# A change to a kernel

A Trainium2 kernel in raw Bass for eight cores. Each change is traced through the code before it is run; then its result is given, and at the end why.

## The inputs

From the reference program:

~~~python
kernel_name = 'mk_sandwich_d1_jaxref_2048_b9e46c'
def setup_inputs(seed: int = 0):
    np.random.seed(seed)
    _w = jnp.asarray
    def _L0_attn_setup():
        import jax, jax.numpy as jnp
        import numpy as np
        B, N, E, H = (1, 4096, 2048, 16)
        D = E // H
        DEGREE = 4
        LN_EPS = 1e-05
        ROPE_BASE = 10000.0
        def rope_cos_sin(n, d):
            inv_freq = 1.0 / ROPE_BASE ** (jnp.arange(0, d, 2, dtype=jnp.float32) / d)
            t = jnp.arange(n, dtype=jnp.float32)[:, None] * inv_freq[None, :]
            return (jnp.cos(t), jnp.sin(t))
        def apply_rope(x, cos, sin):
            x1, x2 = jnp.split(x, 2, axis=-1)
            c = cos[None, :, None, :]
            s = sin[None, :, None, :]
            return jnp.concatenate([x1 * c - x2 * s, x1 * s + x2 * c], axis=-1)
        def layernorm(x, scale, bias, eps=LN_EPS):
            m = jnp.mean(x, axis=-1, keepdims=True)
            v = jnp.var(x, axis=-1, keepdims=True)
            return (x - m) * jax.lax.rsqrt(v + eps) * scale + bias
        def polynomial_attention(q, k, v, degree, is_causal):
            a = jnp.einsum('bhnd,bhmd->bhnm', q, k) ** degree
            if is_causal:
                a = jnp.tril(a)
            denom = jnp.sum(a, axis=-1, keepdims=True)
            return jnp.einsum('bhnm,bhmd->bhnd', a / denom, v)
        key = jax.random.key(seed)
        k0, k1, k2 = jax.random.split(key, 3)
        x = jax.random.normal(k0, (B, N, E), dtype=jnp.float32)
        w_qkv = jax.random.normal(k1, (E, 3 * E), dtype=jnp.float32) * (1.0 / np.sqrt(E))
        w_out = jax.random.normal(k2, (E, E), dtype=jnp.float32) * (1.0 / np.sqrt(E))
        ln_scale = jnp.ones((D,), dtype=jnp.float32)
        ln_bias = jnp.zeros((D,), dtype=jnp.float32)
        return {'x': x, 'w_qkv': w_qkv, 'w_out': w_out, 'ln_scale': ln_scale, 'ln_bias': ln_bias}
    _L0_attn_in = _L0_attn_setup()
    def _L0_ffn_setup():
        import jax, jax.numpy as jnp
        import numpy as np
        def binarize_weight(w):
            alpha = jnp.mean(jnp.abs(w), axis=tuple(range(1, w.ndim)), keepdims=True)
            bw = jnp.where(w >= 0, 1.0, -1.0) * alpha
            return jax.lax.stop_gradient(bw - w) + w
        key = jax.random.key(seed)
        k1, k2, k3 = jax.random.split(key, 3)
        in_features, out_features = (2048, 2048)
        x = jax.random.normal(k1, (8, 2048, in_features), dtype=jnp.float32)
        std = np.sqrt(2.0 / out_features).astype(np.float32)
        weight = jax.random.normal(k2, (out_features, in_features), dtype=jnp.float32) * std
        bias = jax.random.normal(k3, (out_features,), dtype=jnp.float32) * 0.01
        return {'x': x, 'weight': weight, 'bias': bias}
    _L0_ffn_in = _L0_ffn_setup()
    _d = {
        "L0_attn_x": _L0_attn_in["x"],
        "L0_attn_w_qkv": _L0_attn_in["w_qkv"],
        "L0_attn_w_out": _L0_attn_in["w_out"],
        "L0_attn_ln_scale": _L0_attn_in["ln_scale"],
        "L0_attn_ln_bias": _L0_attn_in["ln_bias"],
        "L0_ffn_weight": _L0_ffn_in["weight"],
        "L0_ffn_bias": _L0_ffn_in["bias"],
    }
    _x0 = _d["L0_attn_x"]
    _d["L0_attn_x"] = jax.random.normal(jax.random.fold_in(jax.random.key(seed), 1), (8, 2048, 2048), dtype=_x0.dtype)
    del _x0
    return _d
~~~

## The kernel

This version passes the check below. Parts that the changes do not touch are left out, as marked.

~~~python
import contextlib
import numpy as np
import ml_dtypes
import concourse.bass as bass
import concourse.mybir as mybir
from concourse.ap import AP
from concourse.bass_utils import run_bass_kernel_spmd
F32 = mybir.dt.float32
BF16 = mybir.dt.bfloat16
FP8 = mybir.dt.float8e4
AOT = mybir.AluOpType
ACTF = mybir.ActivationFunctionType
AX = mybir.AxisListType
N = 2048
E = 2048
H = 16
D = 128
MC = 16
KC = 16
NB = 4
EPS = 1e-5
LAG = 4
BLAG = 2
SHIFT = 3
def host_consts():
    inv = 1.0 / (10000.0 ** (np.arange(0, D, 2, dtype=np.float32) / D))
    t = np.arange(N, dtype=np.float32)[:, None] * inv[None, :]
    cos = np.cos(t).astype(np.float32)
    sin = np.sin(t).astype(np.float32)
    return {
        "ctab": np.ascontiguousarray(
            np.concatenate([cos, cos], 1).astype(ml_dtypes.bfloat16)),
        "stab": np.ascontiguousarray(
            np.concatenate([-sin, sin], 1).astype(ml_dtypes.bfloat16)),
        "tri": np.triu(np.ones((128, 128), np.float32)).astype(ml_dtypes.bfloat16),
    }
class Seen:
    def __init__(self, eng):
        self.eng = eng
        self.top = {}
    def wait_ge(self, sem, value):
        if value > self.top.get(sem.name, 0):
            self.eng.wait_ge(sem, value)
            self.top[sem.name] = value
def unit(h, i, j):
    return h * 40 + 2 * i * (i + 1) + j
def attention_steps(h):
    for i in range(NB):
        nj = 4 * i + 4
        for j in range(nj):
            yield ("s", h, i, j)
        yield ("end", h, i, nj)
    yield ("spill", h, 0, 0)
def projection_steps(h):
    for m in range(MC):
        yield ("qkv", h, m, 0)
    yield ("stats", h, 0, 0)
    for m in range(MC):
        yield ("norm", h, m, 0)
    yield ("final", h, 0, 0)
def steps():
    yield ("wload", 0, 0, 0)
    yield ("wload", 1, 0, 0)
    for h in range(H + 1):
        uq = list(projection_steps(h)) if h < H else []
        ua = list(attention_steps(h - 1)) if h >= 1 else []
        ia = 0
        for iq, one in enumerate(uq):
            yield one
            want = int(round((iq + 1 - SHIFT) * len(ua) / max(1, len(uq) - SHIFT)))
            while ia < min(max(0, want), len(ua)):
                yield ua[ia]
                ia += 1
        while ia < len(ua):
            yield ua[ia]
            ia += 1
        if h + 2 < H:
            yield ("wload", h + 2, 0, 0)
        if h == 0:
            yield ("fwload", 0, 0, 0)
        elif h < H:
            yield ("fwsign", h - 1, 0, 0)
            yield ("fwload", h, 0, 0)
        else:
            yield ("fwsign", H - 1, 0, 0)
        if h == H - 1:
            yield ("wout", 0, 0, 0)
def build_nc():
    nc = bass.Bass("TRN2", target_bir_lowering=False)
    xh = nc.dram_tensor("xb", [N, E], F32, kind="ExternalInput")
    wqkv = nc.dram_tensor("wqkv", [E, 3 * E], F32, kind="ExternalInput")
    wout = nc.dram_tensor("wout", [E, E], F32, kind="ExternalInput")
    gam = nc.dram_tensor("gam", [D], F32, kind="ExternalInput")
    bet = nc.dram_tensor("bet", [D], F32, kind="ExternalInput")
    fwt = nc.dram_tensor("fwt", [E, E], F32, kind="ExternalInput")
    fb = nc.dram_tensor("fb", [E], F32, kind="ExternalInput")
    ctabh = nc.dram_tensor("ctab", [N, D], BF16, kind="ExternalInput")
    stabh = nc.dram_tensor("stab", [N, D], BF16, kind="ExternalInput")
    trih = nc.dram_tensor("tri", [128, 128], BF16, kind="ExternalInput")
    out_h = nc.dram_tensor("out", [N, E], F32, kind="ExternalOutput")
    attn_h = nc.dram_tensor("attn_sc", [MC, 128, H, 128], BF16, kind="Internal")
    sgn_h = nc.dram_tensor("sgn_sc", [E, E], FP8, kind="Internal")
    with contextlib.ExitStack() as top:
        TE = top.enter_context
        def sem(name):
            return TE(nc.semaphore(name))
        LNXT = TE(nc.sbuf_tensor("LNXT", [128, KC * N], BF16))
        GAM = TE(nc.sbuf_tensor("GAM", [128, 1], F32))
        BET = TE(nc.sbuf_tensor("BET", [128, 1], F32))
        CP = TE(nc.sbuf_tensor("CP", [128, 8], F32))
        ACC = TE(nc.sbuf_tensor("ACC", [128, E], F32))
        ONE = TE(nc.sbuf_tensor("ONE", [128, 128], F32))
        C_ZERO, C_I128, C_I2048, C_EPS, C_TWO, C_ONE = 0, 1, 2, 3, 4, 5
        def cp(col):
            return CP[:, col:col + 1]
        with contextlib.ExitStack() as sA:
            TA = sA.enter_context
            CT = TA(nc.sbuf_tensor("CT", [128, MC * 128], BF16))
            ST = TA(nc.sbuf_tensor("ST", [128, MC * 128], BF16))
            TRI = TA(nc.sbuf_tensor("TRI", [128, 128], BF16))
            DEN = [TA(nc.sbuf_tensor(f"DEN{i}", [128, 16], F32)) for i in range(2)]
            RINV = [TA(nc.sbuf_tensor(f"RINV{i}", [128, 16], F32)) for i in range(2)]
            OUTH = [TA(nc.sbuf_tensor(f"OUTH{i}", [128, N], BF16)) for i in range(2)]
            AFM = [TA(nc.sbuf_tensor(f"AFM{i}", [128, N], BF16)) for i in range(2)]
            XB = [TA(nc.sbuf_tensor(f"XB{i}", [128, E], F32)) for i in range(2)]
            LNC = [TA(nc.sbuf_tensor(f"LNC{i}", [128, E], BF16)) for i in range(2)]
            XS = TA(nc.sbuf_tensor("XS", [128, 8], F32))
            WH = [TA(nc.sbuf_tensor(f"WH{i}", [128, KC * 384], BF16)) for i in range(2)]
            QR = TA(nc.sbuf_tensor("QR", [128, MC * 256], F32))
            T1 = [TA(nc.sbuf_tensor(f"T1{i}", [128, 256], F32)) for i in range(2)]
            T2 = [TA(nc.sbuf_tensor(f"T2{i}", [128, 256], F32)) for i in range(2)]
            SUMS = TA(nc.sbuf_tensor("SUMS", [128, 32], F32))
            SS = TA(nc.sbuf_tensor("SS", [128, 32], F32))
            MEANS = TA(nc.sbuf_tensor("MEANS", [128, 32], F32))
            RQ = TA(nc.sbuf_tensor("RQ", [128, 32], F32))
            SMA = TA(nc.sbuf_tensor("SMA", [128, 32], F32))
            SMB = TA(nc.sbuf_tensor("SMB", [128, 32], F32))
            QN = TA(nc.sbuf_tensor("QN", [128, MC * 256], BF16))
            P4S = [TA(nc.sbuf_tensor(f"P4S{i}", [128, 128], F32)) for i in range(4)]
            QFM = [TA(nc.sbuf_tensor(f"QFM{i}", [128, N], BF16)) for i in range(2)]
            KFM = [TA(nc.sbuf_tensor(f"KFM{i}", [128, N], BF16)) for i in range(2)]
            VPAD = [TA(nc.sbuf_tensor(f"VPAD{i}", [128, MC * 129], BF16))
                    for i in range(2)]
            S4B = [TA(nc.sbuf_tensor(f"S4B{i}", [128, 512], BF16)) for i in range(6)]
            PQ = [TA(nc.psum_tensor(f"PQ{i}", [128, 512], F32)) for i in range(2)]
            PS = [TA(nc.psum_tensor(f"PS{i}", [128, 512], F32)) for i in range(4)]
            PV = [TA(nc.psum_tensor(f"PV{i}", [128, 512], F32)) for i in range(2)]
# ... lines 148 to 153 left out
        with contextlib.ExitStack() as sB:
            TB = sB.enter_context
            SW = TB(nc.sbuf_tensor("SW", [128, KC * E], FP8))
            X = [TB(nc.sbuf_tensor(f"X{i}", [128, E], F32)) for i in range(5)]
            Y = TB(nc.sbuf_tensor("Y", [128, E], F32))
            ALPHB = TB(nc.sbuf_tensor("ALPHB", [128, E], F32))
            JUNK = TB(nc.sbuf_tensor("JUNK", [128, E], BF16))
            LN2C = [TB(nc.sbuf_tensor(f"LN2C{i}", [128, E], BF16)) for i in range(2)]
            L2F = [TB(nc.sbuf_tensor(f"L2F{i}", [128, E], BF16)) for i in range(3)]
            AT = [TB(nc.sbuf_tensor(f"AT{i}", [128, H * 128], BF16)) for i in range(3)]
            BST = TB(nc.sbuf_tensor("BST", [128, 24], F32))
            OST = TB(nc.sbuf_tensor("OST", [128, 24], F32))
            BM = [TB(nc.sbuf_tensor(f"BM{i}", [128, 8], F32)) for i in range(5)]
            OM = [TB(nc.sbuf_tensor(f"OM{i}", [128, 8], F32)) for i in range(2)]
            CM = [TB(nc.sbuf_tensor(f"CM{i}", [128, 8], F32)) for i in range(2)]
            PB = TB(nc.psum_tensor("PB", [128, E], F32))
            PC = TB(nc.psum_tensor("PC", [128, E], F32))
        d_gam, d_bet, d_bias = sem("d_gam"), sem("d_bet"), sem("d_bias")
# ... lines 172 to 177 left out
        d_ct, d_st, d_tri = sem("d_ct"), sem("d_st"), sem("d_tri")
        d_x = [sem(f"d_x{i}") for i in range(2)]
        d_xt = [sem(f"d_xt{i}") for i in range(2)]
        d_w = [[sem(f"d_w{i}_{k}") for k in range(3)] for i in range(2)]
        d_qk = [sem(f"d_qk{k}") for k in range(2)]
        d_at = [sem(f"d_at{i}") for i in range(2)]
        d_as = [sem(f"d_as{i}") for i in range(2)]
        d_fw = [sem(f"d_fw{i}") for i in range(2)]
        d_fs = [sem(f"d_fs{i}") for i in range(2)]
        consts, ones = sem("consts"), sem("ones")
        xst, xsd, lnc = sem("xst"), sem("xsd"), sem("lnc")
        pq, t1s, t2s, vp, qr = sem("pq"), sem("t1s"), sem("t2s"), sem("vp"), sem("qr")
        sq, hst, hsd, qn, qf = sem("sq"), sem("hst"), sem("hsd"), sem("qn"), sem("qf")
        ps, s2, s4, tri, pvd = sem("ps"), sem("s2"), sem("s4"), sem("tri"), sem("pvd")
        den, lnd, rin, oh = sem("den"), sem("lnd"), sem("rin"), sem("oh")
# ... lines 193 to 200 left out
        def stage_a_over(w):
            w.wait_ge(pvd, 640)
            w.wait_ge(oh, 256)
            w.wait_ge(ala, 16)
            w.wait_ge(d_as[0], 128)
            w.wait_ge(d_as[1], 128)
            w.wait_ge(d_fs[0], 128)
            w.wait_ge(d_fs[1], 128)
        def row_steps():
            for c in range(MC + BLAG):
                if c < MC:
                    yield ("proj", c)
                if c >= BLAG:
                    yield ("ffn", c - BLAG)
        def ln_smalls_v(w, v, S, b0, stp, base, dev, nth, ready):
            for s, value in ready:
                w.wait_ge(s, value)
            v.tensor_scalar(S[:, b0 + 2:b0 + 3], S[:, b0:b0 + 1], cp(C_I2048), None,
                            AOT.mult, AOT.bypass).then_inc(stp, 1)
            v.tensor_scalar(S[:, b0 + 3:b0 + 4], S[:, b0 + 1:b0 + 2], cp(C_I2048), None,
                            AOT.mult, AOT.bypass).then_inc(stp, 1)
            w.wait_ge(stp, base + 1)
            v.tensor_tensor(S[:, b0 + 4:b0 + 5], S[:, b0 + 2:b0 + 3],
                            S[:, b0 + 2:b0 + 3], AOT.mult).then_inc(stp, 1)
            w.wait_ge(stp, base + 3)
            v.tensor_tensor(S[:, b0 + 4:b0 + 5], S[:, b0 + 3:b0 + 4],
                            S[:, b0 + 4:b0 + 5], AOT.subtract).then_inc(stp, 1)
            w.wait_ge(dev, nth + 1)
            v.reciprocal(S[:, b0 + 6:b0 + 7], S[:, b0 + 5:b0 + 6]).then_inc(stp, 1)
            w.wait_ge(stp, base + 5)
        def ln_root_s(w, s, S, b0, stp, base, dev):
            w.wait_ge(stp, base + 4)
            s.activation(S[:, b0 + 5:b0 + 6], S[:, b0 + 4:b0 + 5], ACTF.Sqrt,
                         bias=cp(C_EPS)).then_inc(dev, 1)
        def pv_unit_t(w, t, h, i, j):
            u = unit(h, i, j)
            par = h % 2
            r = j - 4 * i
            s0 = 128 * max(0, r)
            w.wait_ge(s4, u + 1)
            if r >= 0:
                w.wait_ge(tri, 16 * h + 4 * i + r + 1)
            w.wait_ge(vp, 16 * (h + 1))
            w.wait_ge(ones, 2)
            if j == 0:
                w.wait_ge(oh, 16 * h + 4 * i)
            for sub in range(max(0, r), 4):
                bank, off = sub // 2, 256 * (sub % 2)
                mm = t.matmul(PV[bank][:, off:off + 129],
                              S4B[u % 6][:, 128 * sub - s0:128 * sub - s0 + 128],
                              VPAD[par][:, j * 129:j * 129 + 129],
                              start=(j == 0 and sub % 2 == 0),
                              stop=(j == 4 * i + sub and sub % 2 == 1))
                if sub == 3:
                    mm.then_inc(pvd, 1)
        def tensor_program(t):
            w = Seen(t)
            for kind, h, a, b in steps():
                if kind == "qkv":
                    par, m, n = h % 2, a, h * 16 + a
                    w.wait_ge(d_xt[m % 2], 16 * (m // 2 + 1))
                    for k in range(3):
                        w.wait_ge(d_w[par][k], 16 * (h // 2 + 1))
                    w.wait_ge(vp, n - 1)
                    for kc in range(KC):
# ... lines 266 to 270 left out
                    mm.then_inc(pq, 1)
                elif kind == "s":
                    i, j = a, b
                    par, u = h % 2, unit(h, i, j)
                    s0 = 128 * max(0, j - 4 * i)
                    w.wait_ge(qf, 2 * (h + 1))
                    w.wait_ge(s2, u - 3)
                    t.matmul(PS[u % 4][:, 0:512 - s0],
# ... lines 279 to 281 left out
                    if j >= LAG:
                        pv_unit_t(w, t, h, i, j - LAG)
                elif kind == "end":
                    for j in range(max(0, b - LAG), b):
                        pv_unit_t(w, t, h, a, j)
# ... lines 287 to 317 left out
        def wc_plane(kc):
            return XB0B[:, 0:E] if kc % 2 == 0 else XB1B[:, E:2 * E]
        def bits_plane(kc):
            return XB0U[:, 0:E] if kc % 2 == 0 else XB1U[:, E:2 * E]
        def sg_plane(kc):
            return XB0E[:, 2 * E + (kc % 2) * E:2 * E + (kc % 2 + 1) * E]
        def vector_program(v):
# ... lines 325 to 335 left out
            for c in range(MC):
# ... lines 337 to 341 left out
                ln_smalls_v(w, v, XS, 0, xst, 7 * c + 2, xsd, c, [(xst, 7 * c + 2)])
                w.wait_ge(d_xt[b], 16 * (c // 2))
                v.tensor_scalar(LNC[b][:], XB[b][:], XS[:, 2:3], XS[:, 6:7],
                                AOT.subtract, AOT.mult).then_inc(lnc, 1)
            w.wait_ge(d_ct, 16)
            w.wait_ge(d_st, 16)
            w.wait_ge(d_tri, 16)
            w.wait_ge(ones, 4)
            for kind, h, a, bb in steps():
                par = h % 2
                if kind == "qkv":
# ... lines 353 to 358 left out
                    v.tensor_tensor(T2[b][:],
                                    AP(PQ[b], 64, [[512, 128], [128, 2], [-64, 2], [1, 64]]),
                                    AP(ST, m * 128, [[MC * 128, 128], [0, 2], [1, 128]]),
                                    AOT.mult).then_inc(t2s, 1)
                    w.wait_ge(pvd, 40 * (h - 1))
                    v.tensor_copy(VPAD[par][:, m * 129:m * 129 + 128],
                                  PQ[b][:, 256:384]).then_inc(vp, 1)
                    w.wait_ge(t1s, n + 1)
                    w.wait_ge(t2s, n + 1)
                    for k in range(2):
                        col = 2 * m + k
                        o = m * 256 + k * 128
                        v.scalar_tensor_tensor(
                            QR[:, o:o + 128], T1[b][:, k * 128:(k + 1) * 128], cp(C_ZERO),
                            T2[b][:, k * 128:(k + 1) * 128], AOT.add, AOT.add,
                            accum_out=SUMS[:, col:col + 1]).then_inc(qr, 1)
                elif kind == "stats":
                    w.wait_ge(qr, 32 * (h + 1))
                    v.tensor_scalar(MEANS[:], SUMS[:], cp(C_I128), None, AOT.mult,
                                    AOT.bypass).then_inc(hst, 1)
                    w.wait_ge(sq, 32 * (h + 1))
                    v.tensor_scalar(SMA[:], SS[:], cp(C_I128), None, AOT.mult,
                                    AOT.bypass).then_inc(hst, 1)
                    w.wait_ge(hst, 5 * h + 1)
                    v.tensor_tensor(SMB[:], MEANS[:], MEANS[:], AOT.mult).then_inc(hst, 1)
                    w.wait_ge(hst, 5 * h + 3)
                    v.tensor_tensor(SMA[:], SMA[:], SMB[:], AOT.subtract).then_inc(hst, 1)
                    w.wait_ge(hsd, h + 1)
                    v.reciprocal(RQ[:], SMB[:]).then_inc(hst, 1)
                elif kind == "norm":
                    m = a
                    w.wait_ge(hst, 5 * h + 5)
                    for k in range(2):
# ... lines 392 to 394 left out
                        v.tensor_scalar(
                            QN[:, k * N + m * 128:k * N + m * 128 + 128],
                            QR[:, o:o + 128], MEANS[:, col:col + 1], RQ[:, col:col + 1],
                            AOT.subtract, AOT.mult).then_inc(qn, 1)
                elif kind == "s" and bb - 4 * a >= 0:
                    u = unit(h, a, bb)
                    w.wait_ge(s4, u + 1)
                    v.tensor_tensor(S4B[u % 6][:, 0:128], S4B[u % 6][:, 0:128], TRI[:],
                                    AOT.mult).then_inc(tri, 1)
                elif kind == "end":
                    i = a
                    w.wait_ge(pvd, unit(h, i, bb - 1) + 1)
                    for sub in range(4):
                        bank, off = sub // 2, 256 * (sub % 2)
                        v.tensor_copy(DEN[par][:, i * 4 + sub:i * 4 + sub + 1],
                                      PV[bank][:, off + 128:off + 129]).then_inc(den, 1)
                    w.wait_ge(rin, 4 * h + i + 1)
                    w.wait_ge(d_at[par], 16 * (h // 2))
                    for sub in range(4):
                        blk = i * 4 + sub
                        bank, off = sub // 2, 256 * (sub % 2)
                        v.tensor_scalar(OUTH[par][:, blk * 128:(blk + 1) * 128],
                                        PV[bank][:, off:off + 128],
                                        RINV[par][:, blk:blk + 1], None,
                                        AOT.mult, AOT.bypass).then_inc(oh, 1)
                elif kind == "fwsign":
                    kc = h
# ... lines 422 to 504 left out
        def scalar_program(s):
# ... lines 506 to 509 left out
            w.wait_ge(d_gam, 16)
            w.wait_ge(d_bet, 16)
            for kind, h, a, bb in steps():
                par = h % 2
                if kind == "qkv":
                    m, n = a, h * 16 + a
                    w.wait_ge(hst, 5 * h)
                    for k in range(2):
                        col = 2 * m + k
                        o = m * 256 + k * 128
                        w.wait_ge(qr, 2 * n + k + 1)
                        w.wait_ge(sq, 2 * n + k - 3)
                        s.activation(P4S[col % 4][:], QR[:, o:o + 128], ACTF.Square,
                                     accum_out=SS[:, col:col + 1]).then_inc(sq, 1)
                elif kind == "stats":
                    w.wait_ge(hst, 5 * h + 4)
                    s.activation(SMB[:], SMA[:], ACTF.Sqrt, bias=cp(C_EPS)).then_inc(hsd, 1)
                elif kind == "final":
                    for k, fm in ((0, QFM), (1, KFM)):
                        w.wait_ge(d_qk[k], 16 * (h + 1))
                        s.activation(fm[par][:], fm[par][:], ACTF.Identity, bias=BET[:],
                                     scale=GAM[:]).then_inc(qf, 1)
                elif kind == "s":
                    i, j = a, bb
                    u = unit(h, i, j)
                    nj = 512 - 128 * max(0, j - 4 * i)
                    w.wait_ge(ps, u + 1)
                    s.activation(S2B[u % 4][:, 0:nj], PS[u % 4][:, 0:nj],
                                 ACTF.Square).then_inc(s2, 1)
                    w.wait_ge(s2, u + 1)
                    w.wait_ge(pvd, u - 5)
                    s.activation(S4B[u % 6][:, 0:nj], S2B[u % 4][:, 0:nj],
                                 ACTF.Square).then_inc(s4, 1)
                elif kind == "end":
                    i = a
                    w.wait_ge(den, 16 * h + 4 * i + 4)
                    w.wait_ge(oh, 16 * (h - 1))
                    s.activation(RINV[par][:, i * 4:i * 4 + 4], DEN[par][:, i * 4:i * 4 + 4],
                                 ACTF.Ln).then_inc(lnd, 1)
                    w.wait_ge(lnd, 4 * h + i + 1)
                    s.activation(RINV[par][:, i * 4:i * 4 + 4], RINV[par][:, i * 4:i * 4 + 4],
                                 ACTF.Exp, scale=-1.0).then_inc(rin, 1)
# ... lines 552 to 573 left out
        def gpsimd_program(g):
# ... lines 575 to 588 left out
            for kind, h, a, b in steps():
                par = h % 2
                if kind == "wload":
                    w.wait_ge(pq, 16 * (h - 1))
                    for k, off in enumerate((h * 128, E + h * 128, 2 * E + h * 128)):
                        g.dma_start(out=AP(WH[par], k * 128,
                                           [[KC * 384, 128], [384, 16], [1, 128]]),
                                    in_=AP(wqkv, off, [[3 * E, 128], [3 * E * 128, 16],
                                                       [1, 128]])).then_inc(d_w[par][k], 16)
                elif kind == "spill":
                    w.wait_ge(d_at[par], 16 * (h // 2 + 1))
                    g.dma_start(out=AP(attn_h, h * 128,
                                       [[H * 128, 128], [128 * H * 128, 16], [1, 128]]),
                                in_=AP(AFM[par], 0, [[N, 128], [128, 16], [1, 128]])
                                ).then_inc(d_as[par], 16)
# ... lines 604 to 610 left out
                elif kind == "fwsign":
# ... lines 612 to 654 left out
        def sync_program(y):
            w = Seen(y)
            for c in range(MC):
                b = c % 2
                w.wait_ge(lnc, c + 1)
                y.dma_start_transpose(
                    AP(LNXT, c * 128, [[KC * N, 128], [N, 16], [1, 128]]),
                    AP(LNC[b], 0, [[E, 128], [128, 16], [1, 128]])).then_inc(d_xt[b], 16)
# ... lines 663 to 678 left out
            stage_a_over(w)
# ... lines 680 to 688 left out
        def _(t):
            tensor_program(t)
        @block.vector
        def _(v):
            vector_program(v)
        @block.scalar
        def _(s):
            scalar_program(s)
        @block.gpsimd
        def _(g):
            gpsimd_program(g)
        @block.sync
        def _(y):
            sync_program(y)
    return nc
_CACHE = {}
# ... lines 705 to 725 left out
~~~

## The check

Each version is built for the chip and then run in the instruction-level simulator with its race detector on. The run must end, and the outputs must be finite and agree with the reference within bounds. A version can fail by a data race, a semaphore race, a deadlock, NaN or inf, wrong values, a read of memory that it has not written, or a refusal by the build. The simulator fills memory that was never written with NaN and refuses most reads of bytes that still belong to an earlier tile.

## Change 1, to the kernel above

~~~diff
--- before.py
+++ after.py
@@ -21,7 +21,6 @@
 EPS = 1e-5
 LAG = 4
 BLAG = 2
-SHIFT = 3
 def host_consts():
     inv = 1.0 / (10000.0 ** (np.arange(0, D, 2, dtype=np.float32) / D))
     t = np.arange(N, dtype=np.float32)[:, None] * inv[None, :]
@@ -44,46 +43,66 @@
             self.top[sem.name] = value
 def unit(h, i, j):
     return h * 40 + 2 * i * (i + 1) + j
+def width(i, j):
+    return 512 - 128 * max(0, j - 4 * i)
+def squared_by_vector(h, u):
+    return h >= H - 2 and u % 2 == 1
 def attention_steps(h):
-    for i in range(NB):
-        nj = 4 * i + 4
-        for j in range(nj):
-            yield ("s", h, i, j)
-        yield ("end", h, i, nj)
-    yield ("spill", h, 0, 0)
-def projection_steps(h):
-    for m in range(MC):
-        yield ("qkv", h, m, 0)
-    yield ("stats", h, 0, 0)
-    for m in range(MC):
-        yield ("norm", h, m, 0)
-    yield ("final", h, 0, 0)
+    order = [(i, j) for i in range(NB) for j in range(4 * i + 4)]
+    slot, place = [], 0
+    for k, (i, j) in enumerate(order):
+        place = max(place + (3 if j == 0 and i > 0 else 0), k + LAG)
+        slot.append(place)
+        place += 0 if j % 2 == 0 else 1
+    done = 0
+    for k in range(max(slot) + 1):
+        if k < len(order):
+            i, j = order[k]
+            yield 0.35 + 0.65 * width(i, j) / 512, ("s", h, i, j)
+        while done < len(order) and slot[done] <= k:
+            i, j = order[done]
+            yield 0.0, ("pv", h, i, j)
+            if j == 4 * i + 1 or j == 4 * i + 3:
+                yield 0.0, ("epi", h, i, (j - 4 * i) // 2)
+            done += 1
+    yield 0.0, ("spill", h, 0, 0)
 def steps():
     yield ("wload", 0, 0, 0)
     yield ("wload", 1, 0, 0)
-    for h in range(H + 1):
-        uq = list(projection_steps(h)) if h < H else []
-        ua = list(attention_steps(h - 1)) if h >= 1 else []
-        ia = 0
-        for iq, one in enumerate(uq):
-            yield one
-            want = int(round((iq + 1 - SHIFT) * len(ua) / max(1, len(uq) - SHIFT)))
-            while ia < min(max(0, want), len(ua)):
-                yield ua[ia]
-                ia += 1
+    for p in range(H + 2):
+        ua = list(attention_steps(p - 2)) if p >= 2 else []
+        total = sum(weight for weight, _ in ua)
+        done, ia, normed = 0.0, 0, 0
+        if 1 <= p <= H:
+            yield ("stats", p - 1, 0, 0)
+        for m in range(MC):
+            if 1 <= p <= H:
+                while normed < min(MC, (m + 1) * 16 / 13):
+                    yield ("norm", p - 1, normed, 0)
+                    normed += 1
+                if m == 12:
+                    yield ("final", p - 1, 0, 0)
+                if m == 15:
+                    yield ("gain", p - 1, 0, 0)
+            for q in range(4):
+                if p < H:
+                    yield ("qkv", p, m, q)
+                while ia < len(ua) and done <= total * (4 * m + q + 1) / 64:
+                    done += ua[ia][0]
+                    yield ua[ia][1]
+                    ia += 1
+            if m == 1 and 1 <= p and p + 1 < H:
+                yield ("wload", p + 1, 0, 0)
+            if m == 2 and 1 <= p <= H:
+                yield ("fwload", p - 1, 0, 0)
+            if m == 8 and 1 <= p <= H:
+                yield ("fwsign", p - 1, 0, 0)
+            if m == 14 and 1 <= p <= H:
+                yield ("fwstore", p - 1, 0, 0)
         while ia < len(ua):
-            yield ua[ia]
+            yield ua[ia][1]
             ia += 1
-        if h + 2 < H:
-            yield ("wload", h + 2, 0, 0)
-        if h == 0:
-            yield ("fwload", 0, 0, 0)
-        elif h < H:
-            yield ("fwsign", h - 1, 0, 0)
-            yield ("fwload", h, 0, 0)
-        else:
-            yield ("fwsign", H - 1, 0, 0)
-        if h == H - 1:
+        if p == H - 1:
             yield ("wout", 0, 0, 0)
 def build_nc():
     nc = bass.Bass("TRN2", target_bir_lowering=False)
@@ -118,33 +137,36 @@
             CT = TA(nc.sbuf_tensor("CT", [128, MC * 128], BF16))
             ST = TA(nc.sbuf_tensor("ST", [128, MC * 128], BF16))
             TRI = TA(nc.sbuf_tensor("TRI", [128, 128], BF16))
-            DEN = [TA(nc.sbuf_tensor(f"DEN{i}", [128, 16], F32)) for i in range(2)]
             RINV = [TA(nc.sbuf_tensor(f"RINV{i}", [128, 16], F32)) for i in range(2)]
             OUTH = [TA(nc.sbuf_tensor(f"OUTH{i}", [128, N], BF16)) for i in range(2)]
             AFM = [TA(nc.sbuf_tensor(f"AFM{i}", [128, N], BF16)) for i in range(2)]
             XB = [TA(nc.sbuf_tensor(f"XB{i}", [128, E], F32)) for i in range(2)]
-            LNC = [TA(nc.sbuf_tensor(f"LNC{i}", [128, E], BF16)) for i in range(2)]
+            LNC = TA(nc.sbuf_tensor("LNC", [128, 2 * E], BF16))
             XS = TA(nc.sbuf_tensor("XS", [128, 8], F32))
             WH = [TA(nc.sbuf_tensor(f"WH{i}", [128, KC * 384], BF16)) for i in range(2)]
             QR = TA(nc.sbuf_tensor("QR", [128, MC * 256], F32))
             T1 = [TA(nc.sbuf_tensor(f"T1{i}", [128, 256], F32)) for i in range(2)]
             T2 = [TA(nc.sbuf_tensor(f"T2{i}", [128, 256], F32)) for i in range(2)]
-            SUMS = TA(nc.sbuf_tensor("SUMS", [128, 32], F32))
-            SS = TA(nc.sbuf_tensor("SS", [128, 32], F32))
+            QST = TA(nc.sbuf_tensor("QST", [128, 192], F32))
             MEANS = TA(nc.sbuf_tensor("MEANS", [128, 32], F32))
             RQ = TA(nc.sbuf_tensor("RQ", [128, 32], F32))
             SMA = TA(nc.sbuf_tensor("SMA", [128, 32], F32))
             SMB = TA(nc.sbuf_tensor("SMB", [128, 32], F32))
+            SMC = TA(nc.sbuf_tensor("SMC", [128, 32], F32))
             QN = TA(nc.sbuf_tensor("QN", [128, MC * 256], BF16))
-            P4S = [TA(nc.sbuf_tensor(f"P4S{i}", [128, 128], F32)) for i in range(4)]
             QFM = [TA(nc.sbuf_tensor(f"QFM{i}", [128, N], BF16)) for i in range(2)]
             KFM = [TA(nc.sbuf_tensor(f"KFM{i}", [128, N], BF16)) for i in range(2)]
             VPAD = [TA(nc.sbuf_tensor(f"VPAD{i}", [128, MC * 129], BF16))
                     for i in range(2)]
-            S4B = [TA(nc.sbuf_tensor(f"S4B{i}", [128, 512], BF16)) for i in range(6)]
+            S4B = [TA(nc.sbuf_tensor(f"S4B{i}", [128, 512], BF16)) for i in range(5)]
+            S4B += [LNC[:, 2064 + i * 512:2064 + (i + 1) * 512] for i in range(3)]
             PQ = [TA(nc.psum_tensor(f"PQ{i}", [128, 512], F32)) for i in range(2)]
             PS = [TA(nc.psum_tensor(f"PS{i}", [128, 512], F32)) for i in range(4)]
-            PV = [TA(nc.psum_tensor(f"PV{i}", [128, 512], F32)) for i in range(2)]
+            PV = TA(nc.psum_tensor("PV", [128, 1024], F32))
+            def vpad(h, off, n):
+                if h % 3 < 2:
+                    return VPAD[h % 3][:, off:off + n]
+                return LNC[:, off:off + n]
             XB0B = XB[0].bitcast(BF16)
             XB1B = XB[1].bitcast(BF16)
             S2B = [XB1B[:, i * 512:(i + 1) * 512] for i in range(4)]
@@ -187,9 +209,9 @@
         consts, ones = sem("consts"), sem("ones")
         xst, xsd, lnc = sem("xst"), sem("xsd"), sem("lnc")
         pq, t1s, t2s, vp, qr = sem("pq"), sem("t1s"), sem("t2s"), sem("vp"), sem("qr")
-        sq, hst, hsd, qn, qf = sem("sq"), sem("hst"), sem("hsd"), sem("qn"), sem("qf")
+        qst, hst, hsd, qn, qf = sem("qst"), sem("hst"), sem("hsd"), sem("qn"), sem("qf")
         ps, s2, s4, tri, pvd = sem("ps"), sem("s2"), sem("s4"), sem("tri"), sem("pvd")
-        den, lnd, rin, oh = sem("den"), sem("lnd"), sem("rin"), sem("oh")
+        s4v, rin, oh = sem("s4v"), sem("rin"), sem("oh")
         sg, absd, ala = sem("sg"), sem("absd"), sem("ala")
         pal, alb = sem("pal"), sem("alb")
         pb, pc = sem("pb"), sem("pc")
@@ -198,9 +220,19 @@
                                        sem("orc"), sem("l2c"))
         mul, yb, ysq, cst, csd, xsh, fin = (sem("mul"), sem("yb"), sem("ysq"), sem("cst"),
                                             sem("csd"), sem("xsh"), sem("fin"))
+        s4_at = {}
+        by_vector = by_scalar = 0
+        for u in range(40 * H):
+            if squared_by_vector(u // 40, u):
+                by_vector += 1
+                s4_at[u] = (s4v, by_vector)
+            else:
+                by_scalar += 1
+                s4_at[u] = (s4, by_scalar)
         def stage_a_over(w):
             w.wait_ge(pvd, 640)
             w.wait_ge(oh, 256)
+            w.wait_ge(d_qk[1], 256)
             w.wait_ge(ala, 16)
             w.wait_ge(d_as[0], 128)
             w.wait_ge(d_as[1], 128)
@@ -232,58 +264,54 @@
             w.wait_ge(stp, base + 4)
             s.activation(S[:, b0 + 5:b0 + 6], S[:, b0 + 4:b0 + 5], ACTF.Sqrt,
                          bias=cp(C_EPS)).then_inc(dev, 1)
-        def pv_unit_t(w, t, h, i, j):
-            u = unit(h, i, j)
-            par = h % 2
-            r = j - 4 * i
-            s0 = 128 * max(0, r)
-            w.wait_ge(s4, u + 1)
-            if r >= 0:
-                w.wait_ge(tri, 16 * h + 4 * i + r + 1)
-            w.wait_ge(vp, 16 * (h + 1))
-            w.wait_ge(ones, 2)
-            if j == 0:
-                w.wait_ge(oh, 16 * h + 4 * i)
-            for sub in range(max(0, r), 4):
-                bank, off = sub // 2, 256 * (sub % 2)
-                mm = t.matmul(PV[bank][:, off:off + 129],
-                              S4B[u % 6][:, 128 * sub - s0:128 * sub - s0 + 128],
-                              VPAD[par][:, j * 129:j * 129 + 129],
-                              start=(j == 0 and sub % 2 == 0),
-                              stop=(j == 4 * i + sub and sub % 2 == 1))
-                if sub == 3:
-                    mm.then_inc(pvd, 1)
         def tensor_program(t):
             w = Seen(t)
             for kind, h, a, b in steps():
                 if kind == "qkv":
                     par, m, n = h % 2, a, h * 16 + a
-                    w.wait_ge(d_xt[m % 2], 16 * (m // 2 + 1))
-                    for k in range(3):
-                        w.wait_ge(d_w[par][k], 16 * (h // 2 + 1))
-                    w.wait_ge(vp, n - 1)
-                    for kc in range(KC):
+                    if b == 0:
+                        w.wait_ge(d_xt[m % 2], 16 * (m // 2 + 1))
+                        for k in range(3):
+                            w.wait_ge(d_w[par][k], 16 * (h // 2 + 1))
+                        w.wait_ge(vp, n - 1)
+                    for kc in range(4 * b, 4 * b + 4):
                         mm = t.matmul(
                             PQ[m % 2][:, 0:384],
                             LNXT[:, kc * N + m * 128:kc * N + m * 128 + 128],
                             WH[par][:, kc * 384:(kc + 1) * 384],
                             start=(kc == 0), stop=(kc == KC - 1))
-                    mm.then_inc(pq, 1)
+                    if b == 3:
+                        mm.then_inc(pq, 1)
                 elif kind == "s":
                     i, j = a, b
                     par, u = h % 2, unit(h, i, j)
-                    s0 = 128 * max(0, j - 4 * i)
+                    s0 = 512 - width(i, j)
                     w.wait_ge(qf, 2 * (h + 1))
                     w.wait_ge(s2, u - 3)
                     t.matmul(PS[u % 4][:, 0:512 - s0],
                              KFM[par][:, j * 128:(j + 1) * 128],
                              QFM[par][:, i * 512 + s0:(i + 1) * 512],
                              start=True, stop=True).then_inc(ps, 1)
-                    if j >= LAG:
-                        pv_unit_t(w, t, h, i, j - LAG)
-                elif kind == "end":
-                    for j in range(max(0, b - LAG), b):
-                        pv_unit_t(w, t, h, a, j)
+                elif kind == "pv":
+                    i, j = a, b
+                    u = unit(h, i, j)
+                    r = j - 4 * i
+                    s0 = 512 - width(i, j)
+                    w.wait_ge(*s4_at[u])
+                    if r >= 0:
+                        w.wait_ge(tri, 16 * h + 4 * i + r + 1)
+                    w.wait_ge(vp, 16 * (h + 1))
+                    w.wait_ge(ones, 5)
+                    for sub in range(max(0, r), 4):
+                        if j == 0 and sub % 2 == 0:
+                            w.wait_ge(oh, 16 * h + 4 * i + sub - 2)
+                        mm = t.matmul(
+                            PV[:, 256 * sub:256 * sub + 129],
+                            S4B[u % 8][:, 128 * sub - s0:128 * sub - s0 + 128],
+                            vpad(h, j * 129, 129),
+                            start=(j == 0 and sub % 2 == 0),
+                            stop=(j == 4 * i + sub and sub % 2 == 1))
+                    mm.then_inc(pvd, 1)
             stage_a_over(w)
             for nb in range(4):
                 mm = t.matmul(PC[:, nb * 512:(nb + 1) * 512], ONE[:],
@@ -341,15 +369,19 @@
                                        AOT.mult, accum_out=XS[:, 1:2]).then_inc(xst, 1)
                 ln_smalls_v(w, v, XS, 0, xst, 7 * c + 2, xsd, c, [(xst, 7 * c + 2)])
                 w.wait_ge(d_xt[b], 16 * (c // 2))
-                v.tensor_scalar(LNC[b][:], XB[b][:], XS[:, 2:3], XS[:, 6:7],
+                v.tensor_scalar(LNC[:, b * E:(b + 1) * E], XB[b][:], XS[:, 2:3], XS[:, 6:7],
                                 AOT.subtract, AOT.mult).then_inc(lnc, 1)
             w.wait_ge(d_ct, 16)
             w.wait_ge(d_st, 16)
-            w.wait_ge(d_tri, 16)
             w.wait_ge(ones, 4)
+            w.wait_ge(d_xt[0], 128)
+            w.wait_ge(d_xt[1], 128)
+            v.memset(AP(LNC, 128, [[2 * E, 128], [129, 16], [1, 1]]), 1.0).then_inc(ones, 1)
+            w.wait_ge(d_gam, 16)
+            w.wait_ge(d_bet, 16)
             for kind, h, a, bb in steps():
                 par = h % 2
-                if kind == "qkv":
+                if kind == "qkv" and bb == 3:
                     m, n = a, h * 16 + a
                     b = m % 2
                     w.wait_ge(pq, n + 1)
@@ -360,34 +392,35 @@
                                     AP(PQ[b], 64, [[512, 128], [128, 2], [-64, 2], [1, 64]]),
                                     AP(ST, m * 128, [[MC * 128, 128], [0, 2], [1, 128]]),
                                     AOT.mult).then_inc(t2s, 1)
-                    w.wait_ge(pvd, 40 * (h - 1))
-                    v.tensor_copy(VPAD[par][:, m * 129:m * 129 + 128],
-                                  PQ[b][:, 256:384]).then_inc(vp, 1)
                     w.wait_ge(t1s, n + 1)
                     w.wait_ge(t2s, n + 1)
+                    v.tensor_tensor(QR[:, m * 256:(m + 1) * 256], T1[b][:], T2[b][:],
+                                    AOT.add).then_inc(qr, 1)
+                    w.wait_ge(qr, n + 1)
+                    w.wait_ge(hst, 7 * h)
                     for k in range(2):
                         col = 2 * m + k
                         o = m * 256 + k * 128
-                        v.scalar_tensor_tensor(
-                            QR[:, o:o + 128], T1[b][:, k * 128:(k + 1) * 128], cp(C_ZERO),
-                            T2[b][:, k * 128:(k + 1) * 128], AOT.add, AOT.add,
-                            accum_out=SUMS[:, col:col + 1]).then_inc(qr, 1)
+                        v.bn_stats(QST[:, col * 6:col * 6 + 6],
+                                   QR[:, o:o + 128]).then_inc(qst, 1)
                 elif kind == "stats":
-                    w.wait_ge(qr, 32 * (h + 1))
-                    v.tensor_scalar(MEANS[:], SUMS[:], cp(C_I128), None, AOT.mult,
+                    w.wait_ge(qst, 32 * (h + 1))
+                    me, ve, mo, vo = (AP(QST, k, [[192, 128], [6, 32]]) for k in (1, 2, 4, 5))
+                    v.tensor_tensor(SMA[:], me, mo, AOT.add).then_inc(hst, 1)
+                    v.tensor_tensor(SMB[:], me, mo, AOT.subtract).then_inc(hst, 1)
+                    v.tensor_tensor(SMC[:], ve, vo, AOT.add).then_inc(hst, 1)
+                    w.wait_ge(hst, 7 * h + 2)
+                    v.tensor_tensor(SMB[:], SMB[:], SMB[:], AOT.mult).then_inc(hst, 1)
+                    v.tensor_scalar(MEANS[:], SMA[:], 0.5, None, AOT.mult,
                                     AOT.bypass).then_inc(hst, 1)
-                    w.wait_ge(sq, 32 * (h + 1))
-                    v.tensor_scalar(SMA[:], SS[:], cp(C_I128), None, AOT.mult,
-                                    AOT.bypass).then_inc(hst, 1)
-                    w.wait_ge(hst, 5 * h + 1)
-                    v.tensor_tensor(SMB[:], MEANS[:], MEANS[:], AOT.mult).then_inc(hst, 1)
-                    w.wait_ge(hst, 5 * h + 3)
-                    v.tensor_tensor(SMA[:], SMA[:], SMB[:], AOT.subtract).then_inc(hst, 1)
+                    w.wait_ge(hst, 7 * h + 4)
+                    v.scalar_tensor_tensor(SMC[:], SMB[:], 32.0, SMC[:], AOT.mult,
+                                           AOT.add).then_inc(hst, 1)
                     w.wait_ge(hsd, h + 1)
                     v.reciprocal(RQ[:], SMB[:]).then_inc(hst, 1)
                 elif kind == "norm":
                     m = a
-                    w.wait_ge(hst, 5 * h + 5)
+                    w.wait_ge(hst, 7 * h + 7)
                     for k in range(2):
                         col = 2 * m + k
                         o = m * 256 + k * 128
@@ -396,26 +429,31 @@
                             QN[:, k * N + m * 128:k * N + m * 128 + 128],
                             QR[:, o:o + 128], MEANS[:, col:col + 1], RQ[:, col:col + 1],
                             AOT.subtract, AOT.mult).then_inc(qn, 1)
-                elif kind == "s" and bb - 4 * a >= 0:
-                    u = unit(h, a, bb)
-                    w.wait_ge(s4, u + 1)
-                    v.tensor_tensor(S4B[u % 6][:, 0:128], S4B[u % 6][:, 0:128], TRI[:],
-                                    AOT.mult).then_inc(tri, 1)
-                elif kind == "end":
-                    i = a
-                    w.wait_ge(pvd, unit(h, i, bb - 1) + 1)
-                    for sub in range(4):
-                        bank, off = sub // 2, 256 * (sub % 2)
-                        v.tensor_copy(DEN[par][:, i * 4 + sub:i * 4 + sub + 1],
-                                      PV[bank][:, off + 128:off + 129]).then_inc(den, 1)
-                    w.wait_ge(rin, 4 * h + i + 1)
+                elif kind == "gain":
+                    for k, fm in ((0, QFM), (1, KFM)):
+                        w.wait_ge(d_qk[k], 16 * (h + 1))
+                        v.tensor_scalar(fm[par][:], fm[par][:], GAM[:], BET[:], AOT.mult,
+                                        AOT.add).then_inc(qf, 1)
+                elif kind == "s" and squared_by_vector(h, unit(h, a, bb)):
+                    u, nj = unit(h, a, bb), width(a, bb)
+                    w.wait_ge(s2, u + 1)
+                    w.wait_ge(pvd, u - 7)
+                    v.tensor_tensor(S4B[u % 8][:, 0:nj], S2B[u % 4][:, 0:nj],
+                                    S2B[u % 4][:, 0:nj], AOT.mult).then_inc(s4v, 1)
+                elif kind == "epi":
+                    i, half = a, bb
+                    blk = i * 4 + 2 * half
+                    w.wait_ge(pvd, unit(h, i, 4 * i + 2 * half + 1) + 1)
+                    v.reciprocal(RINV[par][:, blk:blk + 2],
+                                 AP(PV, half * 512 + 128, [[1024, 128], [256, 2]])
+                                 ).then_inc(rin, 1)
+                    w.wait_ge(rin, 8 * h + 2 * i + half + 1)
                     w.wait_ge(d_at[par], 16 * (h // 2))
-                    for sub in range(4):
-                        blk = i * 4 + sub
-                        bank, off = sub // 2, 256 * (sub % 2)
-                        v.tensor_scalar(OUTH[par][:, blk * 128:(blk + 1) * 128],
-                                        PV[bank][:, off:off + 128],
-                                        RINV[par][:, blk:blk + 1], None,
+                    for sub in range(2 * half, 2 * half + 2):
+                        v.tensor_scalar(OUTH[par][:, (i * 4 + sub) * 128:
+                                                  (i * 4 + sub + 1) * 128],
+                                        PV[:, 256 * sub:256 * sub + 128],
+                                        RINV[par][:, i * 4 + sub:i * 4 + sub + 1], None,
                                         AOT.mult, AOT.bypass).then_inc(oh, 1)
                 elif kind == "fwsign":
                     kc = h
@@ -507,48 +545,30 @@
             w.wait_ge(consts, 6)
             for c in range(MC):
                 ln_root_s(w, s, XS, 0, xst, 7 * c + 2, xsd)
-            w.wait_ge(d_gam, 16)
-            w.wait_ge(d_bet, 16)
             for kind, h, a, bb in steps():
-                par = h % 2
-                if kind == "qkv":
+                if kind == "qkv" and bb == 3:
                     m, n = a, h * 16 + a
-                    w.wait_ge(hst, 5 * h)
-                    for k in range(2):
-                        col = 2 * m + k
-                        o = m * 256 + k * 128
-                        w.wait_ge(qr, 2 * n + k + 1)
-                        w.wait_ge(sq, 2 * n + k - 3)
-                        s.activation(P4S[col % 4][:], QR[:, o:o + 128], ACTF.Square,
-                                     accum_out=SS[:, col:col + 1]).then_inc(sq, 1)
+                    w.wait_ge(t2s, n + 1)
+                    w.wait_ge(pvd, 40 * (h - 2))
+                    s.activation(vpad(h, m * 129, 128), PQ[m % 2][:, 256:384],
+                                 ACTF.Identity).then_inc(vp, 1)
                 elif kind == "stats":
-                    w.wait_ge(hst, 5 * h + 4)
-                    s.activation(SMB[:], SMA[:], ACTF.Sqrt, bias=cp(C_EPS)).then_inc(hsd, 1)
-                elif kind == "final":
-                    for k, fm in ((0, QFM), (1, KFM)):
-                        w.wait_ge(d_qk[k], 16 * (h + 1))
-                        s.activation(fm[par][:], fm[par][:], ACTF.Identity, bias=BET[:],
-                                     scale=GAM[:]).then_inc(qf, 1)
+                    w.wait_ge(hst, 7 * h + 6)
+                    s.activation(SMB[:], SMC[:], ACTF.Sqrt, bias=cp(C_EPS),
+                                 scale=1.0 / 128.0).then_inc(hsd, 1)
                 elif kind == "s":
                     i, j = a, bb
-                    u = unit(h, i, j)
-                    nj = 512 - 128 * max(0, j - 4 * i)
+                    u, nj = unit(h, i, j), width(i, j)
                     w.wait_ge(ps, u + 1)
+                    if u >= 4:
+                        w.wait_ge(*s4_at[u - 4])
                     s.activation(S2B[u % 4][:, 0:nj], PS[u % 4][:, 0:nj],
                                  ACTF.Square).then_inc(s2, 1)
-                    w.wait_ge(s2, u + 1)
-                    w.wait_ge(pvd, u - 5)
-                    s.activation(S4B[u % 6][:, 0:nj], S2B[u % 4][:, 0:nj],
-                                 ACTF.Square).then_inc(s4, 1)
-                elif kind == "end":
-                    i = a
-                    w.wait_ge(den, 16 * h + 4 * i + 4)
-                    w.wait_ge(oh, 16 * (h - 1))
-                    s.activation(RINV[par][:, i * 4:i * 4 + 4], DEN[par][:, i * 4:i * 4 + 4],
-                                 ACTF.Ln).then_inc(lnd, 1)
-                    w.wait_ge(lnd, 4 * h + i + 1)
-                    s.activation(RINV[par][:, i * 4:i * 4 + 4], RINV[par][:, i * 4:i * 4 + 4],
-                                 ACTF.Exp, scale=-1.0).then_inc(rin, 1)
+                    if not squared_by_vector(h, u):
+                        w.wait_ge(s2, u + 1)
+                        w.wait_ge(pvd, u - 7)
+                        s.activation(S4B[u % 8][:, 0:nj], S2B[u % 4][:, 0:nj],
+                                     ACTF.Square).then_inc(s4, 1)
             stage_a_over(w)
             for kind, c in row_steps():
                 if kind == "proj":
@@ -595,12 +615,12 @@
                                            [[KC * 384, 128], [384, 16], [1, 128]]),
                                     in_=AP(wqkv, off, [[3 * E, 128], [3 * E * 128, 16],
                                                        [1, 128]])).then_inc(d_w[par][k], 16)
-                elif kind == "spill":
-                    w.wait_ge(d_at[par], 16 * (h // 2 + 1))
-                    g.dma_start(out=AP(attn_h, h * 128,
-                                       [[H * 128, 128], [128 * H * 128, 16], [1, 128]]),
-                                in_=AP(AFM[par], 0, [[N, 128], [128, 16], [1, 128]])
-                                ).then_inc(d_as[par], 16)
+                elif kind == "s" and b - 4 * a >= 0:
+                    u = unit(h, a, b)
+                    w.wait_ge(d_tri, 16)
+                    w.wait_ge(*s4_at[u])
+                    g.tensor_tensor(S4B[u % 8][:, 0:128], S4B[u % 8][:, 0:128], TRI[:],
+                                    AOT.mult).then_inc(tri, 1)
                 elif kind == "fwload":
                     kc = h
                     w.wait_ge(lnc, 16)
@@ -608,7 +628,7 @@
                     g.dma_start(out=wc_plane(kc),
                                 in_=fwt[kc * 128:(kc + 1) * 128, :]
                                 ).then_inc(d_fw[kc % 2], 16)
-                elif kind == "fwsign":
+                elif kind == "fwstore":
                     kc = h
                     w.wait_ge(sg, kc + 1)
                     g.dma_start(out=sgn_h[kc * 128:(kc + 1) * 128, :],
@@ -659,7 +679,7 @@
                 w.wait_ge(lnc, c + 1)
                 y.dma_start_transpose(
                     AP(LNXT, c * 128, [[KC * N, 128], [N, 16], [1, 128]]),
-                    AP(LNC[b], 0, [[E, 128], [128, 16], [1, 128]])).then_inc(d_xt[b], 16)
+                    AP(LNC, b * E, [[2 * E, 128], [128, 16], [1, 128]])).then_inc(d_xt[b], 16)
             for kind, h, a, b in steps():
                 par = h % 2
                 if kind == "final":
@@ -676,6 +696,11 @@
                         AP(AFM[par], 0, [[N, 128], [128, 16], [1, 128]]),
                         AP(OUTH[par], 0, [[N, 128], [128, 16], [1, 128]])
                     ).then_inc(d_at[par], 16)
+                    w.wait_ge(d_at[par], 16 * (h // 2 + 1))
+                    y.dma_start(out=AP(attn_h, h * 128,
+                                       [[H * 128, 128], [128 * H * 128, 16], [1, 128]]),
+                                in_=AP(AFM[par], 0, [[N, 128], [128, 16], [1, 128]])
+                                ).then_inc(d_as[par], 16)
             stage_a_over(w)
             for c in range(MC):
                 w.wait_ge(l2c, c + 1)
~~~

### Trace

1. The hunks, in diff order.
 - Steps: `SHIFT` goes; `width` and `squared_by_vector` arrive. Period p runs qkv p, stats/norm/final/gain p-1 and attention p-2, with separate "pv" and "epi" steps, and fw steps split in three.
 - Buffers: `DEN`, `SUMS`, `SS`, `P4S` go. `QST`, `SMC` arrive. `LNC` becomes one [128, 4096] tensor that also holds a third V buffer and `S4B` 5..7. `PV` becomes one two-bank tensor.
 - Semaphores: `qst`, `s4v` in; `sq`, `den`, `lnd` out; `s4_at` maps units; `stage_a_over` gains `d_qk[1]`.
 - Tensor: qkv in quarters, pv per unit, `oh` per bank.
 - Vector: `LNC` memset, `bn_stats`, new statistics, gain, odd squares for heads 14 and 15, epi.
 - Scalar: V copy, Sqrt with scale 1/128.
 - GpSimd: the triangle multiply, `fwstore`. Sync: transpose source, and the spill store.

2. Space. `P4S` frees 2048 bytes and one `S4B` 1024; `QST` adds 768 and `SMC` 128. SBUF shrinks. PSUM is 2+4+2 = 8 banks, as before.

3. `LNC` overlap. V occupies 0..2063 (16×129), and `S4B` 5..7 occupy 2064..3599, below 4096. Do the transposes finish first? The memset follows `w.wait_ge(d_xt[0], 128)` and its twin: eight transposes of 16 on each. It writes columns 128, 257, ..., 2063. Scalar's V write for head 2 follows `t2s`, which Vector raises after that memset. `S4B[5]` is written first in head 0's attention, also later. The bytes are ordered. Tensor waits `ones` 5, and the memset's increment follows Vector's wait for 4. The lines that produce the earlier four are left out.

4. V rotation. Head h uses slot h%3; the previous user is h-3. Scalar waits `pvd` 40*(h-2), so for h=3 that is 40: head 0 done. For h=15 it is 520, heads 0..12 done. The copied 128 columns leave the ones column intact.

5. PQ banks. Vector reads T1 and T2 products, then Scalar reads after `t2s` n+1. Vector's queue is strict FIFO on the PSUM page, so T1's read is over too. Tensor writes n after `vp` n-1, meaning copies 0..n-2 are finished; n-2 is the previous user of the bank. No collision.

6. `QR` overlap. Does qkv p overwrite `QR` before norm p-1 reads it? At m=0 the bound is 16/13, so norms 0 and 1 come first; at m=7, bound 9.8, norms to 9; at m=12 all 16. Norm m always precedes qkv m on Vector, the only engine reading and writing `QR`, and Vector's waits for `t1s` and `t2s` n+1, raised by products issued after norm m, cover norm m's read before the `QR` write. The new head's `bn_stats` waits `hst` 7*h, after the preceding stats step.

7. Statistics. Increments are three, two, one, one: seven. `7*h+2` covers the sum and difference; `7*h+4` covers `SMC` and the squared difference; Scalar waits 6; norm waits 7. For 64 even and 64 odd elements, M2 is ve+vo+32·(me−mo)², and division by 128 sits in the Sqrt's scale. That is right if fields 2 and 5 hold count times variance. The Trainium skill does not give that layout; the factors 32 and 1/128 agree with it. MEANS is 0.5 of the sum.

8. Pv schedule and the eight slots. Run `slot`: k=0→4, 1→5, 2→6, 3→7. At k=4, place is 8, plus 3: 11, lag 7. Then 5→11, 6→12, 7→12. k=12→19 and k=24→31 are again lag 7. So pv u comes no later than just after s of u+7. Scalar's square for u+8 waits `pvd` u+1, which that pv supplies, before s u+8 in Tensor's order. Tensor's s u+7 needs `s2` u+4, units 0..u+3, which need nothing later. No cycle here.

9. `S2B`. Unit u overwrites slot u%4 after `s4_at[u-4]`, either engine's final square. Vector reads after `s2` u+1. Head 14 begins at u=560; the table counts each semaphore separately, so a wait meets its own engine's increment.

10. Triangle on GpSimd. It waits `d_tri` and the unit's square and raises `tri`. Sixteen per head in order 4i+r matches Tensor's `16*h + 4*i + r + 1`. The operands are SBUF only, legal for GpSimd. The next writer of the slot waits `pvd`, which follows `tri`.

11. PV banks. Epi half 0 comes after j=4i+1: sub 0 finished at j=4i and sub 1 at 4i+1. The next pv has r=2 and writes subs 2 and 3 only, bank 1, while Vector reads bank 0. Next i, j=0, sub 0 waits `oh` 16h+4i-2. For h=0, i=1 that is 2: half 0 done. Sub 2 waits 4. Crossing heads gives 16h-2, head h-1's third block plus half 0. The start flag on sub 0 clears its bank while sub 1 overwrites, so both groups begin clean. `RINV` is waited with 8h+2i+half+1, eight increments per head.

12. QFM, gain. Final at m=12 follows all norms, and gain at m=15 waits `d_qk` before the in-place scale; attention starts next period on `qf` 2(h+1). Sync's waits in final are partly left out. Vector's epi steps of attention h-2 all precede norm h, so the old readers are finished anyway before `qn` completes. `GAM` and `BET` are waited by Vector.

13. Spill. Sync waits for its own transpose on `d_at` before the store. Its count, eight per parity, gives 128 in `stage_a_over`. The added `d_qk[1]` 256 covers the last transposes.

14. Loads. wload 2 comes in period 1, waits `pq` 16; wload 15 in period 14 waits 224. Each slot's previous head is projected. fwload, fwsign and fwstore keep their order for each kc in 0..15. Their inner waits are partly left out.

15. Cycles across queues. Every wait names an event from an earlier step, or one produced in the same step along a one-way chain (Tensor, Scalar, GpSimd or Vector). Scalar's qkv wait on `t2s` comes from Vector's same step, which needs only `pq`. Stats passes Vector, Scalar, Vector without a loop. No deadlock appears.

16. Weighing. No fault is met. The riskiest access is `S4B[5..7]` and the third V buffer inside `LNC`, closed by the `d_xt` waits of 128 and the `pvd` waits. The open risk is the `bn_stats` field layout. The forecast is a pass.

Verdict before the run: it passes the check (chance of passing: 80 in 100).

### Result

The version passed the check. It also gave the right result on a Trainium2 chip.

## Why change 1 passed

A near version deadlocked:

~~~text
DeadlockException: Deadlock detected!
simulate(): machine quiescent with 5 timeline(s) still parked — deadlock:
  Core 0: ACT waits for an instruction of its own.
  Core 0: ACT is stuck at I-16352 (EventSemaphore, just before kernel.py:564): s4 (Sem164) is 0 and must be >= 1. ACT I-16355 (Activation, kernel.py:569) would add 1, but comes 3 instructions after this wait, on the same engine; 599 more instructions would add to it.
  Core 0: PL is stuck at I-20705 (EventSemaphore, just before kernel.py:621): s4 (Sem164) is 0 and must be >= 1. ACT I-16355 (Activation, kernel.py:569) would add 1, but comes 3 instructions after I-16352, where ACT is stuck; 599 more instructions would add to it.
[cut]
~~~

From that version to this one:

~~~diff
--- before.py
+++ after.py
@@ -561,5 +561,6 @@
                     u, nj = unit(h, i, j), width(i, j)
                     w.wait_ge(ps, u + 1)
-                    w.wait_ge(*s4_at[max(0, u - 4)])
+                    if u >= 4:
+                        w.wait_ge(*s4_at[u - 4])
                     s.activation(S2B[u % 4][:, 0:nj], PS[u % 4][:, 0:nj],
                                  ACTF.Square).then_inc(s2, 1)
~~~

The riskiest place the near version exposes is the new wait before `S2B[u % 4]` is rewritten. Either Scalar or Vector may now do the final square, so here Scalar waits for whichever of them squared unit u-4. The first four units have no earlier unit, and `if u >= 4:` skips the wait for them.

The near version used `s4_at[max(0, u - 4)]`. For u=0 that is `s4_at[0]`, which is `(s4, 1)`, unit 0's own final square. That square comes later in the same step. The message says so: ACT I-16352 waits for `s4` to be at least 1, while I-16355, 3 instructions later on ACT, would add the 1. The two between are likely the first square and the wait on `s2`. `pvd, u - 7` is negative, so `Seen` emits nothing for it.

The count fits: 640 units less 40 squared by Vector leaves 600, which is I-16355 plus the 599 others. PL is stuck behind it, since unit 0 is diagonal and its triangle multiply waits for the same count.

The rule, from the code and the message: an engine must not wait for a count that only its own later instructions supply. In this version u=4 waits for unit 0, which is already queued.

The trace in hindsight. The forecast was right. Step 15 decided it, but only as a general claim. Step 9 quotes "after `s4_at[u-4]`" without trying u=0..3, where `if u >= 4:` emits no wait; the one place the near version broke was therefore not tested. The lags in step 8, the bank counts in step 11 and the seven `hst` increments in step 7 recount correctly. The pass and the chip result support step 7's assumed `bn_stats` layout, count times variance in fields 2 and 5. Steps 3, 12 and 14 leaned partly on left-out lines.

To carry over. When a buffer-reuse wait becomes a lookup of an earlier unit's count, run it for the first units: clamping the index to 0 can make unit 0 wait for its own later increment on the same engine.
